# A change to a kernel

A Trainium2 kernel in raw Bass. Each change is traced through the code before it is run; then its result is given, and at the end why.

## The inputs

From the reference program:

~~~python
kernel_name = 'mk_prb_d1_jaxref_r2_11a9bf'
_drawn_inputs = setup_inputs
def setup_inputs(seed: int=0):
    np.random.seed(seed)
    _w = jnp.asarray
    def _L0_attn_setup():
        import jax, jax.numpy as jnp
        import numpy as np
        B, S, E = (2, 1024, 512)
        H, W_SIZE = (16, 128)
        D = E // H
        key = jax.random.key(seed)
        ks = jax.random.split(key, 7)
        std = 1.0 / np.sqrt(E)
        return {'x': jax.random.normal(ks[0], (B, S, E), dtype=jnp.float32), 'Wq': jax.random.normal(ks[1], (E, E), dtype=jnp.float32) * std, 'bq': jax.random.normal(ks[2], (E,), dtype=jnp.float32) * std, 'Wk': jax.random.normal(ks[3], (E, E), dtype=jnp.float32) * std, 'bk': jax.random.normal(ks[4], (E,), dtype=jnp.float32) * std, 'Wv': jax.random.normal(ks[5], (E, E), dtype=jnp.float32) * std, 'bv': jax.random.normal(ks[6], (E,), dtype=jnp.float32) * std}
    _L0_attn_in = _L0_attn_setup()
    def _L0_ffn_setup():
        import math
        import jax, jax.numpy as jnp
        import numpy as np
        CAPACITY_FACTOR = 1.25
        key = jax.random.key(seed)
        ks = jax.random.split(key, 5)
        B, S, H, F, E = (4, 2048, 512, 512, 32)
        scale_in = 1.0 / math.sqrt(H)
        scale_mid = 1.0 / math.sqrt(F)
        return {'x': jax.random.normal(ks[0], (B, S, H), dtype=jnp.float32), 'w_router': jax.random.normal(ks[1], (H, E), dtype=jnp.float32) * scale_in, 'w_gate': jax.random.normal(ks[2], (E, H, F), dtype=jnp.float32) * scale_in, 'w_up': jax.random.normal(ks[3], (E, H, F), dtype=jnp.float32) * scale_in, 'w_down': jax.random.normal(ks[4], (E, F, H), dtype=jnp.float32) * scale_mid}
    _L0_ffn_in = _L0_ffn_setup()
    _d = {'L0_attn_x': _L0_attn_in['x'], 'L0_attn_Wq': _L0_attn_in['Wq'], 'L0_attn_bq': _L0_attn_in['bq'], 'L0_attn_Wk': _L0_attn_in['Wk'], 'L0_attn_bk': _L0_attn_in['bk'], 'L0_attn_Wv': _L0_attn_in['Wv'], 'L0_attn_bv': _L0_attn_in['bv'], 'L0_ffn_w_router': _L0_ffn_in['w_router'], 'L0_ffn_w_gate': _L0_ffn_in['w_gate'], 'L0_ffn_w_up': _L0_ffn_in['w_up'], 'L0_ffn_w_down': _L0_ffn_in['w_down']}
    _x0 = _d['L0_attn_x']
    _d['L0_attn_x'] = jax.random.normal(jax.random.fold_in(jax.random.key(seed), 1), (8, 1024, 512), dtype=_x0.dtype)
    del _x0
    return _d
def setup_inputs(seed=0):
    import zlib
    import numpy as np
    out = dict(_drawn_inputs(seed))
    spreads = {}
    factors = {'L0_attn_Wq': 2.833, 'L0_attn_bq': 8.0, 'L0_attn_bk': 8.0, 'L0_attn_bv': 8.0}
    for name, (base, spread) in spreads.items():
        noise = np.random.default_rng([zlib.crc32(name.encode()), seed]).standard_normal(out[name].shape)
        drawn = base * np.exp(spread * noise) if base else spread * noise
        out[name] = jnp.asarray(drawn.astype(out[name].dtype))
    for name, factor in factors.items():
        out[name] = (out[name] * factor).astype(out[name].dtype)
    return out
~~~

## The kernel

This version passes the check below. Parts that the changes do not touch are left out, as marked.

~~~python
from contextlib import ExitStack
import numpy as np
import concourse.bass as bass
from concourse import mybir
ALU = mybir.AluOpType
ACT = mybir.ActivationFunctionType
F32 = mybir.dt.float32
F32R = mybir.dt.float32r
BF16 = mybir.dt.bfloat16
U32 = mybir.dt.uint32
I32 = mybir.dt.int32
P = 128
# ... lines 13 to 16 left out
    def wait_ge(self, sem, value):
        if value > self.passed.get(id(sem), 0):
            self.passed[id(sem)] = value
            self.engine.wait_ge(sem, value)
def build(nc, x, Wq, bq, Wk, bk, Wv, bv, w_router, w_gate, w_up, w_down, out):
    B, S, E = x.shape
    H = 16
    D = E // H
    CH = E // D
    HT = S // CH
    BAND = 128
    TOK = B * S
    NX, _, FF = w_gate.shape
    CAP = -(-5 * TOK // (4 * NX))
    SLOTS = NX * CAP
    KT = E // P
    QH = 4
    QT = QH * HT
    NQ = TOK // QT
    QB = H // QH
    NT = S // P
    NS = NQ * NT
    TT = P // CH
    TPQ = QT // P
# ... lines 41 to 45 left out
    NR = -(-CAP // P)
    RW = 6
    RE = 4
    RS = 4
    wide_of = [min(P, CAP - r * P) for r in range(NR)]
    HALF, LAST = E // 2, NR - 1
    assert wide_of[LAST] == P // 2
    SCALE = float(D) ** -0.5
# ... lines 54 to 66 left out
    turn_list = [(s, jj) for s in range(NS) for jj in range(window(s % NT)[1])]
# ... lines 68 to 80 left out
    LAST_STEP = max(late_add_at) + 2
    with ExitStack() as ctx:
        def sem(name):
            return ctx.enter_context(nc.semaphore(name))
        def sb(name, shape, dt=F32, c=None):
            return (c or ctx).enter_context(nc.sbuf_tensor(name, shape, dt))
# ... lines 87 to 91 left out
        p_proj = ps("p_proj", [P, 2, 512])
        p_misc = ps("p_misc", [P, 512])
        token_of = sb("token_of", [P, NR, NX], U32)
        gate_of = sb("gate_of", [P, NR, NX])
        half_row_of = sb("half_row_of", [P, NX], U32)
        which_half = sb("which_half", [P, 1])
        ident = sb("ident", [P, P])
        slot_of = sb("slot_of", [P, NTOK], U32)
        id_gate = sb("id_gate", [P, NTOK, 2])
        c1 = ctx.enter_context(ExitStack())
# ... lines 102 to 119 stand in the diff
        far_pick = sb1("far_pick", [2 * NT, NT])
        ones2 = sb1("ones2", [P, 2])
        stats = sb1("stats", [P, TPQ, 6])
# ... lines 123 to 152 left out
        rden = sb1("rden", [P, 2, NT, QH])
        n_out = sb1("n_out", [P, NT, QH])
# ... lines 155 to 159 left out
        raw_qkv = [vn[:].rearrange("p a t c -> p (a t c)"), ao[:, 0:4, :].rearrange("p t e -> p (t e)"),
                   ao[:, 4:8, :].rearrange("p t e -> p (t e)")]
# ... lines 162 to 174 stand in the diff
        s_pick, s_rsplit = sem("s_pick"), sem("s_rsplit")
# ... lines 176 to 179 left out
        s_xnst = [sem(f"s_xnst{i}") for i in range(TPQ)]
        s_xturn, s_xhi, s_xlo = sem("s_xturn"), sem("s_xhi"), sem("s_xlo")
        s_proj, s_pout, s_phi, s_plo = sem("s_proj"), sem("s_pout"), sem("s_phi"), sem("s_plo")
        s_projv, s_vadd, s_vst = sem("s_projv"), sem("s_vadd"), sem("s_vst")
        s_q = [sem(f"s_q{i}") for i in range(3)]
        s_k = [[sem(f"s_k{i}{j}") for j in range(3)] for i in range(2)]
        s_v = [sem(f"s_v{i}") for i in range(2)]
        s_copy = sem("s_copy")
        s_logit, s_logT, s_logturn, s_route = sem("s_logit"), sem("s_logT"), sem("s_logturn"), sem("s_route")
        s_expl, s_place, s_scatter = sem("s_expl"), sem("s_place"), sem("s_scatter")
        s_score, s_masked, s_negm = sem("s_score"), sem("s_masked"), sem("s_negm")
        s_exp, s_eout, s_turn = sem("s_exp"), sem("s_eout"), sem("s_turn")
        s_turned = [sem("s_turned_act"), sem("s_turned_dve")]
        s_pv, s_att = sem("s_pv"), sem("s_att")
        s_vsum, s_vsplit, s_vturn, s_frow = sem("s_vsum"), sem("s_vsplit"), sem("s_vturn"), sem("s_frow")
        s_far, s_fare, s_dsum, s_den, s_fin, s_add, s_norm = (sem(n) for n in (
            "s_far", "s_fare", "s_dsum", "s_den", "s_fin", "s_add", "s_norm"))
        s_late = [sem(f"s_late{i}") for i in range(LR)]
# ... lines 198 to 206 stand in the diff
        s_xeT, s_xehi, s_xelo = sem("s_xe_turn"), sem("s_xe_hi"), sem("s_xe_lo")
        s_gate, s_up, s_silu, s_hid = sem("s_gate"), sem("s_up"), sem("s_silu"), sem("s_hid")
        s_hhi, s_hlo, s_down, s_y = sem("s_hhi"), sem("s_hlo"), sem("s_down"), sem("s_y")
        ROUTE = 18
# ... lines 211 to 217 stand in the diff
            return v.unsqueeze(2).broadcast_to([P, 4 * QH, D])
# ... lines 219 to 222 left out
        def pe_program(engine):
            w = Once(engine)
            e = engine
            def turn_weights(i):
                w.wait_ge(s_const, N_CONST)
                w.wait_ge(s_wraw[i], 32)
                src = raw_qkv[i].rearrange("p (t e) -> p t e", t=KT)
# ... lines 230 to 236 left out
            def turn_x(tt):
                q, j = divmod(tt, TPQ)
                w.wait_ge(s_xn, tt + 1)
                w.wait_ge(s_vadd, TPQ * (q - 1) + j + 1)
# ... lines 241 to 243 left out
            def project(q, which, f):
# ... lines 245 to 250 left out
                if n % (2 * KT) >= 2:
                    w.wait_ge(s_pout, n - 1)
# ... lines 253 to 257 left out
            def project_v(q, t):
                w.wait_ge(s_whi, 3 * KT)
                w.wait_ge(s_wlo, 3 * KT)
                w.wait_ge(s_pout, 2 * KT * (q + 1) - 1 + t)
# ... lines 262 to 310 left out
            def scores(s, g):
# ... lines 312 to 322 left out
                e.matmul(p_score[:, g % 2, 0:CH * nj * TT],
                         qn[:, row + T * TT:row + (T + 1) * TT, :].rearrange("p t c -> p (t c)"),
                         ks[q % 2][:, :, row + first * TT:row + (first + nj) * TT],
                         start=True, stop=True).then_inc(s_score, 1)
            def turn_probs(s, jj):
# ... lines 328 to 331 left out
                if n >= 2:
                    before = turn_list[n - 2]
                    w.wait_ge(s_turned[before[1] == 1], turned_count[before])
# ... lines 335 to 337 left out
                m.then_inc(s_turn, 1)
# ... lines 339 to 343 left out
            def weigh(s):
                q, T = divmod(s, NT)
                first, nj = window(T)
                w.wait_ge(s_v[q % 2], 16 * QH * (q // 2 + 1))
# ... lines 348 to 358 left out
                m.then_inc(s_pv, 1)
            def far_part(s):
                q, T = divmod(s, NT)
# ... lines 362 to 365 left out
                    w.wait_ge(s_route, ROUTE * min(q + 1, NQ - 1) + R_POS + TPQ - 1)
# ... lines 367 to 375 stand in the diff
                                 start=True, stop=True)
                m.then_inc(s_far, 1)
            def finish(s):
                q, T = divmod(s, NT)
# ... lines 380 to 396 left out
            def step(s):
                q, T = divmod(s, NT)
                ahead, more = q + 1 < NQ, s + 1 < NS
                if T == 7 and q + 2 < NQ:
                    turn_x((q + 2) * TPQ)
                if more:
                    scores(s + 1, 0)
                    scores(s + 1, 1)
                chunk(q, T, 0)
                chunk(q, T, 1)
                if T == 7 and q + 2 < NQ:
                    turn_x((q + 2) * TPQ + 1)
                if T == 0 and ahead:
                    router_products(q + 1)
                if T == 1 and ahead:
                    route_turn(q + 1)
                if T == 3 and q < NQ:
                    far_sums_turn(q)
                if T == 4 and ahead:
                    place(q + 1)
                turn_probs(s, 0)
                if more:
                    scores(s + 1, 2)
                    scores(s + 1, 3)
                turn_probs(s, 1)
                weigh_pair(s)
                if T == 0 and q > 0 or T == 4:
                    far_part(s - 1)
                if T == 1 and q > 0 or T == 5:
                    finish(s - 2)
                if T == 2 and q < NQ:
                    far_sums(q)
# ... lines 429 to 460 stand in the diff
                    i = 3 * x_ + which
                    split_done(i)
                    w.wait_ge(s_xehi, NR * (x_ + 1))
                    w.wait_ge(s_xelo, NR * (x_ + 1))
                    if n >= 2:
                        w.wait_ge(s_hid, n - 1)
                    else:
                        w.wait_ge(s_masked, NS * QH)
                        w.wait_ge(s_turned[0], turned_count[NS - 1, 0])
# ... lines 470 to 477 stand in the diff
                i = 3 * x_ + 2
                for r in range(NR):
                    wd = wide_of[r]
                    n = NR * x_ + r
# ... lines 482 to 484 left out
                        w.wait_ge(s_y, n - 2)
# ... lines 486 to 498 stand in the diff
                            f, (a, b) = j // 3, TERMS[j % 3]
# ... lines 500 to 506 stand in the diff
                turn_x(tt)
# ... lines 508 to 518 left out
            route_turn(0)
# ... lines 520 to 538 stand in the diff
        def act_program(engine):
            w = Once(engine)
            e = engine
            def weights_hi(i):
                for k in range(KT):
                    w.wait_ge(s_wturn, KT * i + k + 1)
                    e.activation(wt[:, i, 0, k, :], turn_banks[k], ACT.Copy).then_inc(s_whi, 1)
            def x_hi(tt):
                q, j = divmod(tt, TPQ)
                w.wait_ge(s_xturn, tt + 1)
                if q:
                    w.wait_ge(s_projv, TPQ * q)
                    w.wait_ge(s_logit, q)
                e.activation(xt[:, 0, :, j * P:(j + 1) * P], p_proj[:, j, :].rearrange("p (k t) -> p k t", k=KT),
                             ACT.Copy).then_inc(s_xhi, 1)
            def stage_out(q, which, f):
                half = f // 2
                w.wait_ge(s_proj, 2 * KT * q + KT * which + f + 1)
                w.wait_ge(s_wraw[which], 32)
                if which:
                    w.wait_ge(s_q[half], 128 * (q + 1))
                elif q:
                    w.wait_ge(s_k[(q - 1) % 2][half], 128 * ((q - 1) // 2 + 1))
                e.activation(stage[:, 1, f, :], p_proj[:, f % 2, 0:QT], ACT.Identity,
                             bias=bias[:, which, f:f + 1]).then_inc(s_pout, 1)
            def logits_out(q):
                w.wait_ge(s_logit, q + 1)
                e.activation(logitT[:], p_misc[0:2 * NX, 0:QT], ACT.Copy).then_inc(s_logT, 1)
# ... lines 567 to 574 left out
            def far_rows_out(q):
                w.wait_ge(s_vturn, q + 1)
                e.activation(far_rows[:, q % 2, :], p_misc[0:2 * NT, 0:P], ACT.Copy).then_inc(s_frow, 1)
            def exps(s, pair):
                q, T = divmod(s, NT)
                par = q % 2
                wd = window(T)[1] * P
                two = slice(2 * pair, 2 * pair + 2)
                w.wait_ge(s_masked, s * QH + 2 * pair + 2)
# ... lines 584 to 586 left out
                for g in (2 * pair, 2 * pair + 1):
                    slot = (s * QH + g) % SR
                    a = e.activation(prob[:, slot, 0:wd], prob[:, slot, 0:wd], ACT.Exp,
                                     bias=neg_max[:, par, T, g:g + 1], scale=SCALE,
# ... lines 591 to 602 left out
            def att_out(s):
                w.wait_ge(s_pv, s + 1)
                w.wait_ge(s_fin, s // 4)
                e.activation(attT[:], p_att[:], ACT.Copy).then_inc(s_att, 1)
            def step(s):
                q, T = divmod(s, NT)
                ahead, more = q + 1 < NQ, s + 1 < NS
                if T == 7 and q + 2 < NQ:
                    x_hi((q + 2) * TPQ)
                if T == 2 and ahead:
                    router_exp(q + 1)
                if T < 4 and ahead:
                    stage_out(q + 1, T // 2, 2 * (T % 2))
                if T == 4 and ahead:
                    stage_out(q + 1, 1, 3)
                if T == 0 and ahead:
                    logits_out(q + 1)
                if T == 3 and q < NQ:
                    far_rows_out(q)
                if T == 7 and q + 2 < NQ:
                    x_hi((q + 2) * TPQ + 1)
                if T < 3 and ahead:
                    stage_out(q + 1, T // 2, 2 * (T % 2) + 1)
                turned(s, 0)
                if more:
                    exps(s + 1, 0)
                    exps(s + 1, 1)
                if T == 0 and q > 0 or T == 4:
                    att_out(s - 1)
                turned(s, 2)
            def attention_done():
                w.wait_ge(s_score, NS * QH)
                w.wait_ge(s_masked, NS * QH)
                w.wait_ge(s_plo, 2 * KT * NQ)
                w.wait_ge(s_turn, len(turn_list))
                w.wait_ge(s_turned[1], turned_count[NS - 1, 1])
                w.wait_ge(s_projv, TPQ * NQ)
                w.wait_ge(s_logit, NQ)
                w.wait_ge(s_logturn, NQ)
                w.wait_ge(s_place, NQ)
                w.wait_ge(s_scatter, 16 * NTOK)
                w.wait_ge(s_vsum, NQ)
                w.wait_ge(s_vturn, NQ)
                w.wait_ge(s_tabturn, 1)
                w.wait_ge(s_copy, 4 * NQ)
                for r in range(XR):
                    w.wait_ge(s_sum[r], 16 * (NTOK // XR))
                for j in range(TPQ):
                    w.wait_ge(s_xnst[j], 16 * NQ)
# ... lines 652 to 657 stand in the diff
                    x_, which = divmod(i - RS, 3)
                    if which == 2:
# ... lines 660 to 673 stand in the diff
                if n >= 2:
                    w.wait_ge(s_hid, n - 1)
                e.activation(sg[:, n % 2], p_score[:, n % 2, 0:CAP], ACT.Silu).then_inc(s_silu, 1)
                w.wait_ge(s_hid, n + 1)
                w.wait_ge(s_down, NR * x_)
                e.activation(hparts[:, 0, f, :], hid[:, x_ % 2, f, 0:LAST * P], ACT.Copy).then_inc(s_hhi, 1)
# ... lines 680 to 690 left out
                x_hi(tt)
# ... lines 692 to 708 stand in the diff
                    if which == 1:
                        for f in range(KT):
                            silu_and_hi(x_, f)
                            if f and x_ + 1 < NX:
                                xe_hi(x_ + 1, f - 1)
                    if i < 3 * NX:
                        split_hi(i)
        def dve_program(engine):
# ... lines 717 to 733 left out
            def layer_norm(tt):
                q, j = divmod(tt, TPQ)
                w.wait_ge(s_newton, 12 * (q + 1))
                if q:
                    w.wait_ge(s_xturn, tt - TPQ + 1)
                    w.wait_ge(s_xnst[j], 16 * q)
# ... lines 740 to 742 left out
            def weights_lo(i):
                for k in range(KT):
                    w.wait_ge(s_wturn, KT * i + k + 1)
                    w.wait_ge(s_whi, KT * i + k + 1)
                    e.tensor_tensor(wt[:, i, 1, k, :], turn_banks[k], wt[:, i, 0, k, :].bitcast(F32),
                                    ALU.subtract).then_inc(s_wlo, 1)
            def split_router():
                w.wait_ge(s_wr, 16)
                e.tensor_copy(wr_parts[:, :, 0, :], wr[:]).then_inc(s_rsplit, 1)
# ... lines 752 to 813 left out
            def far_split(q):
                src = p_misc[:, 0:2 * NT].rearrange("p (t two) -> p t two", two=2)[:, :, 0]
# ... lines 816 to 820 left out
            def masked(s, g):
# ... lines 822 to 824 left out
                wd = window(T)[1] * TT
# ... lines 826 to 844 left out
            def far_weigh(s):
# ... lines 846 to 852 left out
                e.tensor_tensor(cols(far_e[:]), cols(p_misc[:]), wide(eo), ALU.mult).then_inc(s_fare, 1)
                w.wait_ge(s_dsum, 2 * h + 2)
                e.reciprocal(tg(rden[:, par, four, :]), tg(den[:, par, four, :])).then_inc(s_den, 1)
            def far_add(s):
# ... lines 857 to 859 left out
                e.tensor_tensor(far_e[:], p_misc[:], far_e[:], ALU.add).then_inc(s_add, 1)
            def step(s):
                q, T = divmod(s, NT)
                ahead, more = q + 1 < NQ, s + 1 < NS
                if more:
                    masked(s + 1, 0)
                    masked(s + 1, 1)
                if T == 1 and q > 0 or T == 5:
                    far_weigh(s - 2)
                if T == 7 and q + 2 < NQ:
                    x_lo((q + 2) * TPQ)
                if T == 2 and ahead:
                    choose(q + 1)
                if T in (5, 6) and ahead:
                    v_add(q + 1, T - 5)
                if T == 1 and ahead:
                    logits(q + 1)
                if T == 4 and ahead:
                    place(q + 1)
                if more:
                    masked(s + 1, 2)
                    masked(s + 1, 3)
                if T == 7 and q + 2 < NQ:
                    x_lo((q + 2) * TPQ + 1)
                if q + 2 < NQ:
                    if T == 2:
                        for tt in range((q + 2) * TPQ, (q + 3) * TPQ):
                            norm_stats(tt)
                        norm_scale(q + 2)
                    if T in (4, 5):
                        layer_norm((q + 2) * TPQ + T - 4)
                if s < NS:
                    turned(s)
                if T == 1 and q > 0 or T == 5:
                    far_add(s - 2)
                if T == 2 and q < NQ:
                    far_split(q)
# ... lines 897 to 905 stand in the diff
                w.wait_ge(s_exp, NS * 2)
                w.wait_ge(s_turn, len(turn_list))
                w.wait_ge(s_projv, TPQ * NQ)
                w.wait_ge(s_logit, NQ)
                w.wait_ge(s_place, NQ)
                w.wait_ge(s_scatter, 16 * NTOK)
                w.wait_ge(s_vsum, NQ)
                w.wait_ge(s_vturn, NQ)
                w.wait_ge(s_copy, 4 * NQ)
                for r in range(XR):
                    w.wait_ge(s_sum[r], 16 * (NTOK // XR))
# ... lines 917 to 935 stand in the diff
                w.wait_ge(s_silu, n + 1)
                w.wait_ge(s_up, n + 1)
                w.wait_ge(s_down, NR * (x_ - 1))
                e.tensor_tensor(hid[:, x_ % 2, f], sg[:, n % 2], p_turn[:, n % 2, 0:CAP],
                                ALU.mult).then_inc(s_hid, 1)
                w.wait_ge(s_hhi, n + 1)
                e.tensor_tensor(hparts[:, 1, f, :], hid[:, x_ % 2, f, 0:LAST * P], hparts[:, 0, f, :].bitcast(F32),
                                ALU.subtract).then_inc(s_hlo, 1)
            ybank = [p_proj[:, 0, :], p_proj[:, 1, :], p_att[:]]
            def y_out(x_):
                for r in range(NR):
# ... lines 947 to 949 left out
                    w.wait_ge(s_yb[x_ % 2], 16 * NR * (x_ // 2 + 1))
# ... lines 951 to 977 left out
            place(0)
# ... lines 979 to 1000 stand in the diff
                    if which == 1:
                        for f in range(KT):
                            hidden(x_, f)
                            if f and x_ + 1 < NX:
                                xe_lo(x_ + 1, f - 1)
                    if i < 3 * NX:
                        split_lo(i)
                y_out(x_)
        def pool_program(engine):
# ... lines 1010 to 1078 left out
            def stage_split(q, which, f):
                n = 2 * KT * q + KT * which + f
                hi, lo = stage[:, 0, f, :], stage[:, 1, f, :]
# ... lines 1082 to 1085 left out
            def copy_q(q, j):
# ... lines 1087 to 1092 left out
                src = q_land[:].bitcast(F32).rearrange("p c (g t) -> p g t c", g=QH)
# ... lines 1094 to 1133 left out
            def step(s):
                q, T = divmod(s, NT)
                ahead = q + 1 < NQ
                if T in (3, 7) and q < NQ:
                    denominators(s)
                if ahead and T < 3:
                    for f in range(2 * (T % 2), 2 * (T % 2) + 2):
                        stage_split(q + 1, T // 2, f)
                if ahead and T in (3, 4):
                    stage_split(q + 1, 1, T - 1)
                if ahead and T >= 4:
                    copy_q(q + 1, T - 4)
                if T == 4 and ahead:
                    scatter_slots(q + 1)
                if q + 2 < NQ:
                    if T == 3:
                        newton_steps(q + 2)
                    if T == 7:
                        residual((q + 2) * TPQ)
                if T == 0 and 0 < q < NQ - 1:
                    residual((q + 1) * TPQ + 1)
                if T == 1 and 0 < q <= NQ or T == 5 and q < NQ:
                    normalize(s - 2)
# ... lines 1157 to 1163 stand in the diff
                    wd = wide_of[r]
                    e.indirect_dma_start(
                        out=xg[0:wd, x_ % 2, r, :], out_offset=None, in_=xn_rows[:, :],
                        in_offset=bass.IndirectOffsetOnAxis(ap=token_of[0:wd, r, x_:x_ + 1], axis=0),
# ... lines 1168 to 1174 stand in the diff
                    e.indirect_dma_start(
                        out=yb[:, x_ % 2, r, :], out_offset=None, in_=out_rows[:, :],
                        in_offset=bass.IndirectOffsetOnAxis(ap=token_of[:, r, x_:x_ + 1], axis=0),
                        bounds_check=TOK - 1, oob_is_err=False).then_inc(s_yb[x_ % 2], 16)
                e.indirect_dma_start(
# ... lines 1180 to 1191 stand in the diff
                    w.wait_ge(s_y, NR * x_ + r + 1)
                    e.indirect_dma_start(
                        out=out_rows[:, :],
                        out_offset=bass.IndirectOffsetOnAxis(ap=token_of[:, r, x_:x_ + 1], axis=0),
                        in_=yb[:, x_ % 2, r, :], in_offset=None, bounds_check=TOK - 1,
                        oob_is_err=False).then_inc(s_ys[x_ % 2], 16)
                w.wait_ge(s_y, NR * (x_ + 1))
# ... lines 1199 to 1211 left out
                copy_q(0, j)
# ... lines 1213 to 1229 stand in the diff
            gather_base(0)
            for x_ in range(NX):
                if x_ + 2 < NX:
                    gather_x(x_ + 2)
                if x_ + 1 < NX:
                    gather_base(x_ + 1)
                    split_lo(3 * x_ + 5)
                scatter_y(x_)
        def sp_program(engine):
# ... lines 1239 to 1245 left out
            def norm_out(tt):
# ... lines 1247 to 1250 left out
                e.dma_start(xn_rows[tt * P:(tt + 1) * P, :], xn[:, j, :]).then_inc(s_xnst[j], 16)
            def move(q, which, half):
                dst, landed, hi_row, lo_row, _ = landing(q, which)
                w.wait_ge(s_plo, 2 * KT * q + KT * which + 2 * half + 2)
                if which == 0:
                    w.wait_ge(s_copy, 4 * q)
                elif q >= 2:
                    w.wait_ge(s_score, (q - 1) * NT * QH)
                for part, row in ((0, hi_row), (1, lo_row)):
                    for c4 in range(4):
# ... lines 1261 to 1263 left out
                        ).then_inc(landed[half], 16)
            def double(q, which):
                dst, landed, hi_row, _, again = landing(q, which)
                n = q + 1 if which == 0 else q // 2 + 1
                for half in range(2):
                    w.wait_ge(landed[half], 128 * n)
                e.dma_start(dst[again * D:(again + 1) * D, :, :].bitcast(F32),
                            dst[hi_row * D:(hi_row + 1) * D, :, :].bitcast(F32)).then_inc(landed[2], 16)
            def store_v(q):
                w.wait_ge(s_vadd, TPQ * (q + 1))
# ... lines 1274 to 1299 left out
            def step(s):
                q, T = divmod(s, NT)
                ahead = q + 1 < NQ
                if ahead:
                    if T == 2:
                        double(q + 1, 0)
                    if T == 6:
                        double(q + 1, 1)
                    if T == 7:
                        fetch_v(q + 1)
                if ahead:
                    if T < 3:
                        move(q + 1, T // 2, T % 2)
                    if T == 4:
                        move(q + 1, 1, 1)
                    if T == 6:
                        store_v(q + 1)
                if T == 7 and q + 2 < NQ:
                    norm_out((q + 2) * TPQ)
                if T == 0 and 0 < q < NQ - 1:
                    norm_out((q + 1) * TPQ + 1)
                if T == 0 and 0 < q < NQ - 2:
                    for tt in range((q + 2) * TPQ, (q + 3) * TPQ):
                        load_x(tt)
                late_store(s - 1)
                late_load(s)
            def load_w(i):
# ... lines 1327 to 1340 stand in the diff
                e.dma_start(raw_qkv[i].rearrange("p (t e) -> p t e", t=KT),
                            wm.rearrange("(t p) e -> p t e", p=P)).then_inc(s_wraw[i], 16)
                e.dma_start(bias[:, i, :], bm.rearrange("(t p) -> p t", p=P),
                            allow_slow_non_contiguous=True).then_inc(s_wraw[i], 16)
            e.dma_start(bias_v[:], bv.unsqueeze(0).broadcast_to([P, E])).then_inc(s_bv, 16)
            e.dma_start(wr[:], w_router.rearrange("(k p) n -> p k n", p=P)).then_inc(s_wr, 16)
# ... lines 1347 to 1355 left out
            for half in range(2):
                move(0, 1, half)
# ... lines 1358 to 1361 left out
            for tt in range(TPQ, 2 * TPQ):
                norm_out(tt)
# ... lines 1364 to 1384 stand in the diff
                step(s)
            for i in range(RW, 3 * NX):
                load_w(i)
            for p2 in range(2):
                w.wait_ge(s_ys[p2], 16 * NR * (NX // 2))
# ... lines 1390 to 1409 left out
def kernel(**inputs):
# ... lines 1411 to 1414 left out
    for name in _INS:
        a = np.ascontiguousarray(inputs[name])
        arrays[f"in_{name}"] = a
        args.append(nc.dram_tensor(f"in_{name}", a.shape, mybir.dt.from_np(a.dtype), kind="ExternalInput").ap())
# ... lines 1419 to 1423 left out
~~~

## The check

Each version is built for the chip and then run in the instruction-level simulator with its race detector on. The run must end, and the outputs must be finite and agree with the reference within bounds. A version can fail by a data race, a semaphore race, a deadlock, NaN or inf, wrong values, a read of memory that it has not written, or a refusal by the build. The simulator fills memory that was never written with NaN and refuses most reads of bytes that still belong to an earlier tile. The race detector takes semaphore waits and drains, with what follows from them, as order. Queue order serves between TensorE's matmuls and transposes, except in the row-tile case below; on another engine it does not order a compute instruction's write after an earlier compute instruction's read, whatever the distance. It also counts as data races, when nothing orders them, two engines on one PSUM bank and 32-partition quadrant, reads included; two matmuls from different row tiles of one tiling mode into one bank and quadrant; and two Pool instructions in which different Q7 cores both read or both write the same 16 partitions, the cores being counted from each operand's start partition. A wait on an engine's compute instruction covers its earlier compute instructions. Most reads of SBUF or PSUM bytes last written under another tensor's name are refused, padding included.

## Change 1, to the kernel above

~~~diff
--- before.py
+++ after.py
@@ -102,18 +102,19 @@
         def sb1(name, shape, dt=F32):
             return sb(name, shape, dt, c1)
         wt = sb1("wt", [P, 3, 2, KT, E], F32R)
-        bias = sb1("bias", [P, 3, KT])
-        wr = sb1("wr", [P, KT, NX])
-        wr_parts = sb1("wr_parts", [P, KT, 2, NX], F32R)
-        mask = sb1("mask", [P, CH, 3 * TT])
         q_land = sb1("q_land", [96, CH, QT], F32R)
-        qn = sb1("qn", [96, QT, CH], F32R)
-        ks = [sb1(f"ks{i}", [96, CH, QT], F32R) for i in range(2)]
+        ks = [sb1("ks0", [96, CH, QT], F32R)]
         stage = sb1("stage", [P, 2, KT, QT])
         bias_v = sb1("bias_v", [P, E])
         xt = sb1("xt", [P, 2, KT, QT], F32R)
         xn = sb1("xn", [P, TPQ, E])
         res = sb1("res", [P, XR, E])
+        ks.append(sb1("ks1", [96, CH, QT], F32R))
+        bias = sb1("bias", [P, 3, KT])
+        wr = sb1("wr", [P, KT, NX])
+        wr_parts = sb1("wr_parts", [P, KT, 2, NX], F32R)
+        mask = sb1("mask", [P, CH, 3 * TT])
+        qn = sb1("qn", [96, QT, CH], F32R)
         prob = sb1("prob", [P, SR, 3 * P])
         row_max = sb1("row_max", [P, 2, NT, QH])
         vsum = sb1("vsum", [P, 2, NT], F32R)
@@ -162,13 +163,18 @@
         tab_rows = q_land[0:NX, :, :].bitcast(F32).rearrange("n c t -> n (c t)")[:, 0:2 * NR * P]
         c1.close()
         xg = sb("xg", [P, 2, NR, E])
-        wraw = sb("wraw", [P, RW, KT, FF])
+        wraw_first = sb("wraw_first", [P, RE, KT, FF])
+        xe = [sb("xe0", [P, 2, KT, CAP], F32R)]
+        wsplit_first = sb("wsplit_first", [P, RS - 1, 2, KT, FF], F32R)
         yb = sb("yb", [P, 2, NR, E])
-        xe = sb("xe", [P, 2, 2, KT, CAP], F32R)
-        wsplit = sb("wsplit", [P, RS, 2, KT, FF], F32R)
+        xe.append(sb("xe1", [P, 2, KT, CAP], F32R))
+        wraw_rest = sb("wraw_rest", [P, RW - RE, KT, FF])
+        wsplit_rest = sb("wsplit_rest", [P, 1, 2, KT, FF], F32R)
         sg = sb("sg", [P, 2, CAP])
         hid = sb("hid", [P, 2, KT, CAP])
         hparts = sb("hparts", [P, 2, KT, LAST * P], F32R)
+        wraw = [wraw_first[:, i] for i in range(RE)] + [wraw_rest[:, i] for i in range(RW - RE)]
+        wsplit = [wsplit_first[:, i] for i in range(RS - 1)] + [wsplit_rest[:, 0]]
         s_const, s_tab, s_bv, s_wr = sem("s_const"), sem("s_tab"), sem("s_bv"), sem("s_wr")
         s_wraw = [sem(f"s_wraw{i}") for i in range(3)]
         s_wturn, s_whi, s_wlo = sem("s_wturn"), sem("s_whi"), sem("s_wlo")
@@ -198,9 +204,8 @@
         s_resdone = sem("s_resdone")
         s_store = [sem(f"s_store{i}") for i in range(NT)]
         s_tabin, s_tabturn, s_token = sem("s_tabin"), sem("s_tabturn"), sem("s_token")
-        s_clear = sem("s_clear")
         s_ew = [sem(f"s_ew{i}") for i in range(RW)]
-        s_ehi, s_eloD, s_eloP = sem("s_ehi"), sem("s_elo_dve"), sem("s_elo_pool")
+        s_first, s_ehi, s_eloD, s_eloP = sem("s_first"), sem("s_ehi"), sem("s_elo_dve"), sem("s_elo_pool")
         s_xg = [sem(f"s_xg{i}") for i in range(2)]
         s_yb = [sem(f"s_yb{i}") for i in range(2)]
         s_ys = [sem(f"s_ys{i}") for i in range(2)]
@@ -211,7 +216,23 @@
         R_LO, R_LOGIT, R_MAX, R_NTOP, R_IDX, R_TOPF, R_HOT, R_SEEN, R_POS, R_REJ, R_SLOTF, R_SLOT, R_GATE = (
             1, 2, 3, 5, 6, 8, 9, 11, 13, 15, 16, 17, 18)
         N_CONST = 27
+        LAST_Q = NS - NT
+        def xe_bank(n):
+            return p_proj[:, (n + 1) % 2, :] if n < NR else p_misc[:]
         turn_banks = [p_turn[:, 0, :], p_turn[:, 1, :], p_score[:, 0, :], p_score[:, 1, :]]
+        def wait_hi(w, i):
+            if i < 2:
+                w.wait_ge(s_first, 2 * i + 1)
+            else:
+                w.wait_ge(s_ehi, i - 1)
+        def wait_lo(w, i):
+            x_, which = divmod(i, 3)
+            if i < 2:
+                w.wait_ge(s_first, 2 * i + 2)
+            elif which == 2:
+                w.wait_ge(s_eloP, x_ + 1)
+            else:
+                w.wait_ge(s_eloD, 2 * (x_ - 1) + which + 1)
         def landing(q, which):
             return (q_land, s_q, 0, 1, 2) if which == 0 else (ks[q % 2], s_k[q % 2], 0, 2, 1)
         def wide(v):
@@ -367,9 +388,6 @@
                 else:
                     w.wait_ge(s_logT, min(q + 2, NQ - 1) + 1)
                     w.wait_ge(s_add, 2 * q + 1)
-                if s == NS - 1:
-                    w.wait_ge(s_xehi, 1)
-                    w.wait_ge(s_xelo, 1)
                 for t in range(4):
                     m = e.matmul(p_misc[:, t * P:(t + 1) * P],
                                  far_pick_r[:, t0 + t:t0 + t + 1].broadcast_to([2 * NT, P]), far_rows[:, q % 2, :],
@@ -429,32 +447,31 @@
                 turn_probs(s, 2)
             def turn_table():
                 w.wait_ge(s_tabin, 32)
-                w.wait_ge(s_add, 2 * NQ - 1)
+                w.wait_ge(s_vadd, TPQ * NQ)
                 rows = tab_rows.rearrange("n (c two) -> n c two", two=2)
                 for r in range(NR):
                     for v in range(2):
-                        m = e.transpose(p_misc[:, (2 * r + v) * NX:(2 * r + v + 1) * NX],
+                        m = e.transpose(p_proj[:, 0, (2 * r + v) * NX:(2 * r + v + 1) * NX],
                                         rows[:, r * P:(r + 1) * P, v], ident[0:NX, 0:NX])
                 m.then_inc(s_tabturn, 1)
             def turn_xe(x_, r):
                 wd = wide_of[r]
                 n = NR * x_ + r
                 w.wait_ge(s_xg[x_ % 2], 16 * NR * (x_ // 2 + 1))
-                if n:
+                if x_ == 0:
+                    w.wait_ge(s_vadd, TPQ * NQ)
+                    w.wait_ge(s_token, 1)
+                else:
                     w.wait_ge(s_add, 2 * NQ)
-                    w.wait_ge(s_xehi, n)
-                    w.wait_ge(s_xelo, n)
+                w.wait_ge(s_xehi, n if x_ else n - 1)
+                w.wait_ge(s_xelo, n if x_ else n - 1)
                 for k in range(KT):
-                    m = e.transpose(p_misc[:, k * wd:(k + 1) * wd], xg[0:wd, x_ % 2, r, k * P:(k + 1) * P],
+                    m = e.transpose(xe_bank(n)[:, k * wd:(k + 1) * wd], xg[0:wd, x_ % 2, r, k * P:(k + 1) * P],
                                     ident[0:wd, 0:wd])
                 m.then_inc(s_xeT, 1)
             def split_done(i):
-                x_, which = divmod(i, 3)
-                w.wait_ge(s_ehi, i + 1)
-                if which == 2:
-                    w.wait_ge(s_eloP, x_ + 1)
-                else:
-                    w.wait_ge(s_eloD, 2 * x_ + which + 1)
+                wait_hi(w, i)
+                wait_lo(w, i)
             def gate_up(x_, f):
                 n = x_ * KT + f
                 for which, bank, done in ((0, p_score, s_gate), (1, p_turn, s_up)):
@@ -470,8 +487,8 @@
                         w.wait_ge(s_turned[1], turned_count[NS - 1, 1])
                     for j in range(3 * KT):
                         k, (a, b) = j // 3, TERMS[j % 3]
-                        m = e.matmul(bank[:, n % 2, 0:CAP], wsplit[:, i % RS, a, k, f * P:(f + 1) * P],
-                                     xe[:, x_ % 2, b, k, :], start=j == 0, stop=j == 3 * KT - 1)
+                        m = e.matmul(bank[:, n % 2, 0:CAP], wsplit[i % RS][:, a, k, f * P:(f + 1) * P],
+                                     xe[x_ % 2][:, b, k, :], start=j == 0, stop=j == 3 * KT - 1)
                     m.then_inc(done, 1)
             ybank = [p_proj[:, 0, :], p_proj[:, 1, :], p_att[:]]
             def down(x_):
@@ -486,13 +503,14 @@
                     elif n == 2:
                         w.wait_ge(s_att, 2 * NQ)
                     else:
-                        w.wait_ge(s_vadd, TPQ * NQ)
+                        w.wait_ge(s_xehi, NR)
+                        w.wait_ge(s_xelo, NR)
                     if r == LAST:
                         for f in range(KT):
                             for h in range(2):
                                 m = e.matmul(ybank[n % 3][h * wd:(h + 1) * wd, 0:HALF],
                                              hid[:, x_ % 2, f, r * P:r * P + wd],
-                                             wraw[:, i % RW, f, h * HALF:(h + 1) * HALF],
+                                             wraw[i % RW][:, f, h * HALF:(h + 1) * HALF],
                                              start=f == 0, stop=f == KT - 1, skip_group_check=True)
                     else:
                         for j in range(3 * KT):
@@ -500,7 +518,7 @@
                             w.wait_ge(s_hhi, x_ * KT + f + 1)
                             w.wait_ge(s_hlo, x_ * KT + f + 1)
                             m = e.matmul(ybank[n % 3][:, :], hparts[:, a, f, r * P:(r + 1) * P],
-                                         wsplit[:, i % RS, b, f, :], start=j == 0, stop=j == 3 * KT - 1)
+                                         wsplit[i % RS][:, b, f, :], start=j == 0, stop=j == 3 * KT - 1)
                     m.then_inc(s_down, 1)
             turn_weights(0)
             for tt in range(TPQ):
@@ -520,19 +538,21 @@
             place(0)
             for g in range(QH):
                 scores(0, g)
-            for s in range(NS - 2):
+            for s in range(LAST_Q + 2):
                 step(s)
             turn_table()
-            step(NS - 2)
+            for s in range(LAST_Q + 2, NS - 1):
+                step(s)
+            turn_xe(0, 0)
             step(NS - 1)
-            turn_xe(0, 0)
-            step(NS)
-            step(NS + 1)
             turn_xe(0, 1)
             turn_xe(0, 2)
+            step(NS)
             for x_ in range(NX):
                 for f in range(KT):
                     gate_up(x_, f)
+                    if x_ == 0 and f == 0:
+                        step(NS + 1)
                     if f and x_ + 1 < NX:
                         turn_xe(x_ + 1, f - 1)
                 down(x_)
@@ -652,6 +672,17 @@
                 w.wait_ge(s_vst, 16 * NQ)
                 w.wait_ge(s_route, ROUTE * NQ)
                 w.wait_ge(s_vsplit, 2 * NQ)
+                w.wait_ge(s_pv, NS)
+            def first_room():
+                w.wait_ge(s_projv, TPQ * NQ)
+                w.wait_ge(s_logit, NQ)
+                w.wait_ge(s_copy, 4 * NQ)
+                w.wait_ge(s_tabturn, 1)
+                w.wait_ge(s_vadd, TPQ * NQ)
+                for half in range(2):
+                    w.wait_ge(s_k[(NQ - 1) % 2][half], 128 * (NQ // 2))
+                for j in range(TPQ):
+                    w.wait_ge(s_xnst[j], 16 * NQ)
             def split_hi(i):
                 w.wait_ge(s_ew[i % RW], 16 * (i // RW + 1))
                 if i >= RS:
@@ -660,14 +691,14 @@
                         w.wait_ge(s_down, NR * (x_ + 1))
                     else:
                         w.wait_ge((s_gate, s_up)[which], KT * (x_ + 1))
-                e.activation(wsplit[:, i % RS, 0], wraw[:, i % RW], ACT.Copy).then_inc(s_ehi, 1)
+                e.activation(wsplit[i % RS][:, 0], wraw[i % RW], ACT.Copy).then_inc(s_ehi, 1)
             def xe_hi(x_, r):
                 wd = wide_of[r]
                 w.wait_ge(s_xeT, NR * x_ + r + 1)
                 if x_ >= 2:
                     w.wait_ge(s_up, KT * (x_ - 1))
-                e.activation(xe[:, x_ % 2, 0, :, r * P:r * P + wd],
-                             p_misc[:, 0:KT * wd].rearrange("p (k t) -> p k t", k=KT), ACT.Copy).then_inc(s_xehi, 1)
+                e.activation(xe[x_ % 2][:, 0, :, r * P:r * P + wd],
+                             xe_bank(NR * x_ + r)[:, 0:KT * wd].rearrange("p (k t) -> p k t", k=KT), ACT.Copy).then_inc(s_xehi, 1)
             def silu_and_hi(x_, f):
                 n = x_ * KT + f
                 w.wait_ge(s_gate, n + 1)
@@ -692,17 +723,16 @@
             router_exp(0)
             exps(0, 0)
             exps(0, 1)
-            for s in range(NS):
+            for s in range(NS - 1):
                 step(s)
+            first_room()
+            xe_hi(0, 0)
+            step(NS - 1)
+            xe_hi(0, 1)
+            xe_hi(0, 2)
+            step(NS)
+            split_hi(2)
             attention_done()
-            split_hi(0)
-            xe_hi(0, 0)
-            step(NS)
-            split_hi(1)
-            step(NS + 1)
-            xe_hi(0, 1)
-            split_hi(2)
-            xe_hi(0, 2)
             for x_ in range(NX):
                 for which in range(3):
                     i = 3 * (x_ + 1) + which
@@ -897,9 +927,9 @@
             def table_out():
                 w.wait_ge(s_tabturn, 1)
                 for r in range(NR):
-                    e.tensor_copy(token_of[:, r, :], p_misc[:, 2 * r * NX:(2 * r + 1) * NX])
-                    e.tensor_copy(gate_of[:, r, :], p_misc[:, (2 * r + 1) * NX:(2 * r + 2) * NX])
-                e.tensor_scalar(half_row_of[:], p_misc[:, 2 * LAST * NX:(2 * LAST + 1) * NX], 2.0, which_half[:, 0:1],
+                    e.tensor_copy(token_of[:, r, :], p_proj[:, 0, 2 * r * NX:(2 * r + 1) * NX])
+                    e.tensor_copy(gate_of[:, r, :], p_proj[:, 0, (2 * r + 1) * NX:(2 * r + 2) * NX])
+                e.tensor_scalar(half_row_of[:], p_proj[:, 0, 2 * LAST * NX:(2 * LAST + 1) * NX], 2.0, which_half[:, 0:1],
                                 ALU.mult, ALU.add).then_inc(s_token, 1)
             def attention_done():
                 w.wait_ge(s_score, NS * QH)
@@ -917,19 +947,20 @@
                 for j in range(TPQ):
                     w.wait_ge(s_xnst[j], 16 * NQ)
                 w.wait_ge(s_vst, 16 * NQ)
+                w.wait_ge(s_pv, NS)
             def split_lo(i):
                 x_, which = divmod(i, 3)
                 if which == 2:
                     return
-                w.wait_ge(s_ehi, i + 1)
-                e.tensor_tensor(wsplit[:, i % RS, 1], wraw[:, i % RW], wsplit[:, i % RS, 0].bitcast(F32),
+                wait_hi(w, i)
+                e.tensor_tensor(wsplit[i % RS][:, 1], wraw[i % RW], wsplit[i % RS][:, 0].bitcast(F32),
                                 ALU.subtract).then_inc(s_eloD, 1)
             def xe_lo(x_, r):
                 wd = wide_of[r]
-                hi = xe[:, x_ % 2, 0, :, r * P:r * P + wd]
+                hi = xe[x_ % 2][:, 0, :, r * P:r * P + wd]
                 w.wait_ge(s_xehi, NR * x_ + r + 1)
-                e.tensor_tensor(xe[:, x_ % 2, 1, :, r * P:r * P + wd],
-                                p_misc[:, 0:KT * wd].rearrange("p (k t) -> p k t", k=KT), hi.bitcast(F32),
+                e.tensor_tensor(xe[x_ % 2][:, 1, :, r * P:r * P + wd],
+                                xe_bank(NR * x_ + r)[:, 0:KT * wd].rearrange("p (k t) -> p k t", k=KT), hi.bitcast(F32),
                                 ALU.subtract).then_inc(s_xelo, 1)
             def hidden(x_, f):
                 n = x_ * KT + f
@@ -979,22 +1010,18 @@
             for pair in range(2):
                 masked(0, 2 * pair)
                 masked(0, 2 * pair + 1)
-            for s in range(NS - 2):
+            for s in range(LAST_Q + 2):
                 step(s)
             table_out()
-            step(NS - 2)
-            w.wait_ge(s_projv, TPQ * NQ)
-            e.memset(xg[:], 0.0).then_inc(s_clear, 1)
+            for s in range(LAST_Q + 2, NS - 1):
+                step(s)
+            xe_lo(0, 0)
             step(NS - 1)
-            attention_done()
-            split_lo(0)
-            xe_lo(0, 0)
-            step(NS)
-            split_lo(1)
-            step(NS + 1)
             xe_lo(0, 1)
             xe_lo(0, 2)
-            e.memset(yb[:], 0.0).then_inc(s_clear, 1)
+            step(NS)
+            step(NS + 1)
+            attention_done()
             for x_ in range(NX):
                 for which in range(3):
                     i = 3 * (x_ + 1) + which
@@ -1157,7 +1184,7 @@
                 late_add(s)
             def gather_x(x_):
                 w.wait_ge(s_token, 1)
-                w.wait_ge(s_clear, 1)
+                w.wait_ge(s_projv, TPQ * NQ)
                 if x_ >= 2:
                     w.wait_ge(s_xeT, NR * (x_ - 1))
                 for r in range(NR):
@@ -1168,7 +1195,6 @@
                         bounds_check=TOK - 1, oob_is_err=False).then_inc(s_xg[x_ % 2], 16)
             def gather_base(x_):
                 w.wait_ge(s_token, 1)
-                w.wait_ge(s_clear, 2)
                 if x_ >= 2:
                     w.wait_ge(s_ys[x_ % 2], 16 * NR * (x_ // 2))
                 for r in range(LAST):
@@ -1180,12 +1206,22 @@
                     out=yb[:, x_ % 2, LAST, 0:HALF], out_offset=None, in_=out_half_rows[:, :],
                     in_offset=bass.IndirectOffsetOnAxis(ap=half_row_of[:, x_:x_ + 1], axis=0),
                     bounds_check=2 * TOK - 1, oob_is_err=False).then_inc(s_yb[x_ % 2], 16)
+            def first_hi(i):
+                w.wait_ge(s_ew[i], 16)
+                w.wait_ge(s_score, LAST_Q * QH)
+                for half in range(2):
+                    w.wait_ge(s_k[(NQ - 1) % 2][half], 128 * (NQ // 2))
+                e.tensor_copy(wsplit[i][:, 0], wraw[i]).then_inc(s_first, 1)
+            def first_lo(i):
+                w.wait_ge(s_first, 2 * i + 1)
+                e.tensor_tensor(wsplit[i][:, 1], wraw[i], wsplit[i][:, 0].bitcast(F32),
+                                ALU.subtract).then_inc(s_first, 1)
             def split_lo(i):
                 x_, which = divmod(i, 3)
                 if which != 2:
                     return
-                w.wait_ge(s_ehi, i + 1)
-                e.tensor_tensor(wsplit[:, i % RS, 1], wraw[:, i % RW], wsplit[:, i % RS, 0].bitcast(F32),
+                wait_hi(w, i)
+                e.tensor_tensor(wsplit[i % RS][:, 1], wraw[i % RW], wsplit[i % RS][:, 0].bitcast(F32),
                                 ALU.subtract).then_inc(s_eloP, 1)
             def scatter_y(x_):
                 for r in range(LAST):
@@ -1213,17 +1249,25 @@
             for tt in range(TPQ, 2 * TPQ):
                 residual(tt)
             scatter_slots(0)
-            for s in range(NS - 1):
+            for s in range(LAST_Q + 1):
                 step(s)
+            first_hi(0)
+            step(LAST_Q + 1)
+            first_lo(0)
+            step(LAST_Q + 2)
             for j in range(TPQ):
                 w.wait_ge(s_xnst[j], 16 * NQ)
             gather_x(0)
+            step(LAST_Q + 3)
+            first_hi(1)
+            step(LAST_Q + 4)
+            first_lo(1)
+            step(LAST_Q + 5)
             gather_x(1)
-            step(NS - 1)
-            step(NS)
-            step(NS + 1)
+            for s in range(LAST_Q + 6, NS + 1):
+                step(s)
             split_lo(2)
-            for s in range(NS + 2, LAST_STEP):
+            for s in range(NS + 1, LAST_STEP):
                 step(s)
             for t in range(NT):
                 w.wait_ge(s_store[t], 16 * B)
@@ -1327,14 +1371,12 @@
                 x_, which = divmod(i, 3)
                 if i >= RW:
                     before, kind = divmod(i - RW, 3)
-                    w.wait_ge(s_ehi, i - RW + 1)
+                    wait_hi(w, i - RW)
+                    wait_lo(w, i - RW)
                     if kind == 2:
-                        w.wait_ge(s_eloP, before + 1)
                         w.wait_ge(s_down, NR * (before + 1))
-                    else:
-                        w.wait_ge(s_eloD, 2 * before + kind + 1)
                 src = (w_gate, w_up, w_down)[which]
-                e.dma_start(wraw[:, i % RW], src[x_].rearrange("(k p) f -> p k f", p=P)).then_inc(s_ew[i % RW], 16)
+                e.dma_start(wraw[i % RW], src[x_].rearrange("(k p) f -> p k f", p=P)).then_inc(s_ew[i % RW], 16)
             for tt in range(TPQ):
                 load_x(tt)
             for i, (wm, bm) in enumerate(((Wq, bq), (Wk, bk), (Wv, bv))):
@@ -1364,21 +1406,22 @@
                 load_x(tt + TPQ)
             for s in range(NS - 1):
                 step(s)
-                if s == NS - NT:
+                if s == LAST_Q - 1:
+                    w.wait_ge(s_projv, TPQ * NQ)
+                    for i in range(2):
+                        load_w(i)
+                if s == LAST_Q:
                     w.wait_ge(s_scatter, 16 * NTOK)
                     w.wait_ge(s_copy, 4 * NQ)
                     slots = slot_table.rearrange("(n c) two -> n (c two)", n=NX)
                     e.dma_start(tab_rows[:, 0:2 * CAP], slots).then_inc(s_tabin, 16)
                     e.dma_start(tab_rows[:, 2 * CAP:2 * NR * P], slots[:, 2 * LAST * P:2 * CAP]).then_inc(s_tabin, 16)
-            w.wait_ge(s_projv, TPQ * NQ)
-            w.wait_ge(s_logit, NQ)
-            for i in range(RE):
-                load_w(i)
+                    for i in range(2, RE):
+                        load_w(i)
             step(NS - 1)
             step(NS)
             w.wait_ge(s_masked, NS * QH)
-            w.wait_ge(s_pout, 2 * KT * NQ)
-            w.wait_ge(s_tabturn, 1)
+            w.wait_ge(s_turn, len(turn_list))
             for i in range(RE, RW):
                 load_w(i)
             for s in range(NS + 1, LAST_STEP):
~~~

### Trace

1. Hunks in order.
- Layout of c1: `ks0`, `stage`, `bias_v`, `xt`, `xn`, `res` and `ks1` follow `q_land`; the small tensors and `qn` move behind them.
- Second layout: `wraw`, `wsplit` and `xe` are split into first and rest parts; `s_clear` goes and `s_first` comes.
- Helpers: `LAST_Q`, `xe_bank`, `wait_hi` and `wait_lo`.
- PE: `turn_table` moves to `p_proj` bank 0. `turn_xe` for x_ = 0 uses `p_proj` banks 1, 0, 1. Steps are reordered.
- ACT: `first_room`; the hi splits of items 0 and 1 are gone.
- DVE: the table is read from `p_proj`; both memsets are gone.
- Pool: `first_hi` and `first_lo`, with gathers placed earlier.
- SP: `load_w(0)` and `load_w(1)` after step `LAST_Q - 1`, items 2 and 3 after `LAST_Q`, the rest after `s_turn`.

2. Sizes. B·S = 8192, E = 512, D = 32, CH = 16, HT = 64, QT = 256, NQ = 32, NT = 8, NS = 256, TPQ = 2, CAP = 320, NR = 3, LAST_Q = 248. Offsets from the start of c1:
- `wt` 0..49152
- `q_land` 49152..65536
- `ks0` 65536..81920
- `stage` 81920..90112
- `bias_v` ..92160
- `xt` ..100352
- `xn` ..104448
- then `res` and `ks1`

After `c1.close()`:
- `xg` 0..12288
- `wraw_first` 12288..45056
- `xe0` 45056..55296
- `wsplit_first` 55296..104448, in slices of 16384: [0] 55296..71680, [1] 71680..88064, [2] 88064..104448

3. `load_w(0)` and `load_w(1)` write inside `wt`. Are its readers finished? SP waits `s_projv` >= 64, the last V projections. Matmuls complete in program order, and the Q and K projections of q = 31 feed `stage_out` at T up to 4 while `v_add` comes at T = 5, 6. Items 2 and 3 come later under the same wait. The printed order closes this.

4. `xe0` covers the tail of `wt`, then 6144 bytes of `q_land`, `tab_rows` among them (49152..52224). ACT's `first_room` waits `s_projv`, `s_copy` at 128 and `s_tabturn`. DVE's lo part waits `s_xehi` behind it. Every printed reader is covered.

5. `first_hi(0)` on Pool writes `wsplit[0]`, bytes 55296..71680: the last 10240 bytes of `q_land` and the first 6144 of `ks0`. For `ks0`: q = 30 is its last user, and the scores of s = 0..247 number 4·248 = 992, which is `w.wait_ge(s_score, LAST_Q * QH)`. That half closes.

6. For `q_land`, who read it last? Pool itself: `copy_q(q + 1, T - 4)` with source `q_land[:].bitcast(F32).rearrange("p c (g t) -> p g t c", g=QH)`. In step(247), q = 30 and T = 7, so `copy_q(31, 3)` runs. Each group g spans all c, and the overwritten part is c = 6..15 (6144 / 1024 = 6), so the byte ranges meet.

7. Which wait of `first_hi(0)` implies that copy has finished?
- `s_ew[0]` >= 16: SP issues that load after step(247) and `s_projv` >= 64. Its `w.wait_ge(s_copy, 4 * NQ)` comes only at `s == LAST_Q`, after the load was issued. No implication.
- `s_score` >= 992 ends with s = 247, which uses the q = 30 contents of `qn`. The first score needing `copy_q(31, ...)` is number 993. No implication.
- `s_k[1]` >= 128·16: the K moves of q = 31, issued at T = 2 and T = 4 from `stage`. They do not depend on the last copy.

8. Can Pool's own steps close it? Step(247) has `denominators` before the copy. Its residual needs q + 2 < 32, false for q = 30. Step(248) has q = 31, T = 0: `ahead` is false, `0 < q < NQ - 1` is false, and `normalize` needs T = 1 or 5. Only `late_add` remains, whose body is left out. Loads it could await by then are issued by SP before the `s_copy` wait, unless a hidden wait says otherwise. Queue order on Pool does not order a write after an earlier read under the check. The Trainium skill's GPSIMD reference likewise says completion does not hold back the next Pool instruction. So `copy_q(31, 3)` reading and `first_hi(0)` writing are unordered on the printed lines.

9. `first_hi(1)` covers `ks0` and 6144 bytes of `stage`. Pool's `stage_split` goes through `s_plo`, then SP's `move`, then `s_k`, which is waited; that chain closes the same-engine case that step 7 lacks. `first_lo(i)` waits `s_first` at 2i + 1. All four increments come from Pool in sequence, so the counts 1..4 are unambiguous.

10. PSUM. `turn_table` on `p_proj` bank 0 waits `s_vadd` >= 64. `turn_xe(0, 0)` goes to bank 1, and `turn_xe(0, 1)` overwrites bank 0 after `s_token`. `turn_xe(0, 2)` reuses bank 1 with `s_xehi` and `s_xelo` >= 1. `turn_xe(1, 0)` goes to `p_misc` after `s_add` >= 64. `down(0)` waits `s_xehi` and `s_xelo` >= 3. Ordered.

11. The removed memsets. 32·320 = 10240 slots hold at most 8192 tokens, so some slots stay empty. The gathers carry `bounds_check=TOK - 1` (the half-row gather `2 * TOK - 1`) and `oob_is_err=False`. If an empty slot holds an out-of-range index, its `xg` row stays unwritten and `turn_xe` reads bytes last written as `wt`; `yb` would have the same gap. A valid default index would instead make `scatter_y` write that row repeatedly, which argues for out-of-range. The line that fills `slot_table` is left out, as is how such rows are marked, so this stays a strong second suspicion.

12. `split_hi(2)` overwrites `stage` tail, `bias_v`, `xt` and `xn`: `s_k`, `s_vadd`, `s_projv`, `s_logit` and `s_xnst` are waited in `first_room`. Closed.

13. Weighing. The Pool overwrite of `q_land` happens around step 248, ahead of the first `xg` transpose, and no printed line orders it. The missing clear would show later as a refused read. The forecast is a data race at `first_hi(0)`, with the unwritten gather rows as the runner-up.

Verdict before the run: it fails with a data race (chance of passing: 20 in 100).

### Result

The version failed with a data race.

~~~text
RaceCondition: Single-core race (core 0)
WRITE(wsplit_first) without proper synchronization with prior op READ(q_land) which is Pool instruction #1608, but this WRITE is only synchronized with Pool instructions through #1606.
Prior Instruction I-37735 :  PL TensorCopy wait:S[s_score]>=992 out=[dt.float32r@qn_set+768:[[4096, 96], [1024, 4], [1, 256]]] in=[dt.float32@q_land_set+48:[[4096, 96], [64, 4], [1, 16], [256, 16]]]  update:S[s_copy]++1
Current Instruction I-37739 :  PL TensorCopy wait:S[s_k11]>=2048 out=[dt.float32r@wsplit_first_set:[[12288, 128], [1, 2048]]] in=[dt.float32@wraw_first_set:[[8192, 128], [1, 2048]]]  update:S[s_first]++1
~~~

## Trying a fix

Steps 6 to 8 found this race. The `q_land` read at offset +48 with `s_score` >= 992 is `copy_q(31, 3)`, Pool #1608. The `wsplit_first` write is the copy in `first_hi(0)`, ordered only through #1606. It needs `s_copy` at 4·32 = 128.

~~~diff
--- before.py
+++ after.py
@@ -1210,4 +1210,5 @@
                 w.wait_ge(s_ew[i], 16)
                 w.wait_ge(s_score, LAST_Q * QH)
+                w.wait_ge(s_copy, 4 * NQ)
                 for half in range(2):
                     w.wait_ge(s_k[(NQ - 1) % 2][half], 128 * (NQ // 2))
~~~

All 128 counts come from copies that Pool issues by step(247), before `first_hi(0)`, so the wait ends and orders the last `q_land` read before the overwrite. `first_lo(0)`, which reaches the last 2048 bytes of `q_land`, follows through `s_first`. No space is added. The main risk is step 11: without the memsets, gathers that skip an empty slot may leave `xg` or `yb` rows unwritten, a fault that the race would have hidden. Chance of passing: 57 in 100.

The patched version produced NaN or inf.

~~~text
NonfiniteError: yb has 8192 nan elements, 25%
~~~

### A second try, on top of the first

The run shows that the race is gone and that the gap of step 11 now appears. In the message, 8192 at 25% makes 32768 elements, the size of `yb[:, x_ % 2, LAST, 0:HALF]`: 128·256. The 8192 are 32·256, likely partitions 96 to 127, where `ks1`, only 96 partitions high, left bytes unwritten beneath the new `yb`. A gather likely skips an empty slot, whose index exceeds its bound, and the change deleted the memset that `yb` relied on. Both buffers need their zeros before gathering. `xg` is cleared on DVE behind `s_projv`, straight after the table; `yb` on Pool, once `s_store`, `s_score` and `s_sum` show its bytes free. `s_token` counts 2 and 3 signal this without another semaphore.

~~~diff
--- before.py
+++ after.py
@@ -1014,4 +1014,6 @@
                 step(s)
             table_out()
+            w.wait_ge(s_projv, TPQ * NQ)
+            e.memset(xg[:], 0.0).then_inc(s_token, 1)
             for s in range(LAST_Q + 2, NS - 1):
                 step(s)
@@ -1184,5 +1186,5 @@
                 late_add(s)
             def gather_x(x_):
-                w.wait_ge(s_token, 1)
+                w.wait_ge(s_token, 2)
                 w.wait_ge(s_projv, TPQ * NQ)
                 if x_ >= 2:
@@ -1273,4 +1275,9 @@
             for t in range(NT):
                 w.wait_ge(s_store[t], 16 * B)
+            w.wait_ge(s_score, NS * QH)
+            for r in range(XR):
+                w.wait_ge(s_sum[r], 16 * (NTOK // XR))
+            e.memset(yb[:], 0.0).then_inc(s_token, 1)
+            w.wait_ge(s_token, 3)
             gather_base(0)
             for x_ in range(NX):
~~~

Every skipped row now holds zeros written under its own name. The Pool increment follows its wait for `s_token` >= 2, so the count of 1 that PE awaits stays unambiguous, and DVE reaches its memset directly after the first count. Offsets do not move. The remaining risks are a left-out access to `res` not covered by `s_sum` or `s_store`, and another fault after the first expert, which no run has reached. Chance of passing: 74 in 100.

The patched version passed the check.

The run confirms the two repairs together; the patched version was not run on a chip. The `yb` memset cures the NaN. The `xg` memset may be more order than needed: after the first try only `yb` was reported, and no run tested it alone. The patch gives up the removal of both memsets.

- "Every skipped row now holds zeros": from x_ = 2 on, a skipped row can keep an earlier expert's data.
- "Both buffers need their zeros": in this layout a gap is shown for `yb` alone.
- "after the first expert, which no run has reached": the message names no expert.

The partitions and the empty slots' index are guesses at left-out lines.

## Why change 1 failed

The deciding rule comes from the check's statement: queue order on Pool does not order a write after an earlier read. In the kernel before the change, `q_land` lay under `wraw` items 4 and 5 and under `yb`, not under `wsplit`. SP loaded those items after its `w.wait_ge(s_copy, 4 * NQ)`, and DVE cleared `yb` after `attention_done()`, which waits for the same count, so the overwrite was ordered.

The second fault has its own rule, also from the check: memory that was never written holds NaN, and a buffer laid over older tensors is finite only where those or its own writes reached. A gather with `oob_is_err=False` need not fill its destination. Before the change, `e.memset(yb[:], 0.0)` and the wait for `s_clear` at 2 supplied the missing rows.

On a chip the GPSIMD page says core k starts instruction N+1 once its share of N is finished. Both operands start at partition 0, so the same core reads and then overwrites its own partitions. Only the checker objects.

The trace in hindsight. The forecast was right. Step 7 decided it, with step 6 naming the reader.

False:
- Step 5, "writes `wsplit[0]`, bytes 55296..71680": `first_hi(0)` writes only [:, 0], 55296..63488, and misses `ks0`.
- Step 6, "c = 6..15": c = 6..13.
- Step 9, "covers `ks0` and 6144 bytes of `stage`": `first_hi(1)` writes 71680..79872, `ks0` only; the lo half reaches `stage`.
- Step 12, `split_hi(2)` overwriting "`xn`": it ends at 96256, inside `xt`.
- Step 13, "would show later as a refused read": it showed as NaN in `yb`.

Step 8 left `late_add` unseen; the message shows nothing there ordered the pair. Step 11's index argument was a guess on left-out lines, but its suspicion of `yb` was borne out by the first try's run; no run reported `xg`. The patched version restores both memsets and passed.

To carry over. When a buffer is re-laid over another or its first write moves earlier, check that a wait, a drain or what follows from them orders the write after the last read of the old bytes, even where Pool does both; a load that once came after such a wait may now be issued before it. Before dropping a buffer's memset, check that its later writes fill every row that is read, or, where a gather skips rows, that the older tensors beneath left finite bytes there on every partition and that the result does not use them.
